# Third layer: the running sum of every second slot is formed in the PSUM bank by the Tensor engine and stored by the Scalar engine

A Trainium2 kernel in raw Bass, reviewed for correctness before it was run.

## The reference

~~~python
import numpy as np
import jax
import jax.numpy as jnp
def _softmax(x, axis=-1):
    return jax.nn.softmax(x, axis=axis)
def _gelu(x):
    return jax.nn.gelu(x, approximate=True)
def _silu(x):
    return jax.nn.silu(x)
def _sigmoid(x):
    return jax.nn.sigmoid(x)
def _layernorm(x, axis=-1, eps=1e-05):
    m = jnp.mean(x, axis=axis, keepdims=True)
    v = jnp.var(x, axis=axis, keepdims=True)
    return (x - m) / jnp.sqrt(v + eps)
def _scatter_add(tgt, idx, src, axis=0):
    return tgt.at[idx].add(src)
def _segment_sum(src, seg, n):
    return jax.ops.segment_sum(src, seg, n)
kernel_name = 'mk_gnn_resnorm_d2_gnn_r32_a4d7d7'
def setup_inputs(seed: int=0):
    np.random.seed(seed)
    _w = jnp.asarray
    def _rec_inputs():
        import jax
        import jax.numpy as jnp
        _gk = jax.random.key(seed)
        x = -0.0003713 + 1 * jax.random.normal(jax.random.fold_in(_gk, 1), (3125, 256), jnp.float32)
        _s = jax.random.randint(jax.random.fold_in(_gk, 2), (25000,), 0, 3125, jnp.int32)
        _d = jax.random.randint(jax.random.fold_in(_gk, 3), (25000,), 0, 3125, jnp.int32)
        _loop = jnp.arange(3125, dtype=jnp.int32)
        src = jnp.concatenate([_s, _d, _loop])
        dst = jnp.concatenate([_d, _s, _loop])
        _o = jnp.argsort(dst, stable=True)
        src = src[_o]
        dst = dst[_o]
        edge_attr_3 = -1.09012e-05 + 0.99985 * jax.random.normal(jax.random.fold_in(_gk, 11), (53125, 3), jnp.float32)
        return (x, src, dst, edge_attr_3)
    x, src, dst, edge_attr_3 = _rec_inputs()
    def _L0_gnn_setup():
        import jax, jax.numpy as jnp
        import numpy as np
        N = 50000
        E = 25000
        F_DIM = 256
        H = 4
        C = 64
        SLOPE = 0.2
        def gat_layer(x, src, dst, W, a_src, a_dst, bias, heads, out_ch):
            n = x.shape[0]
            xW = (x @ W).reshape(n, heads, out_ch)
            alpha_s = jnp.sum(xW * a_src, axis=-1)
            alpha_d = jnp.sum(xW * a_dst, axis=-1)
            e = jax.nn.leaky_relu(alpha_s[src] + alpha_d[dst], SLOPE)
            m = jax.ops.segment_max(e, dst, num_segments=n)
            w = jnp.exp(e - m[dst])
            z = jax.ops.segment_sum(w, dst, num_segments=n)
            alpha = w / z[dst]
            out = jax.ops.segment_sum(xW[src] * alpha[:, :, None], dst, num_segments=n)
            return out.reshape(n, heads * out_ch) + bias
        key = jax.random.key(seed)
        ks = jax.random.split(key, 11)
        s = 0.05
        return {'x': jax.random.normal(ks[0], (N, F_DIM), jnp.float32), 'edge_index': jax.random.randint(ks[1], (2, E), 0, N), 'W1': jax.random.normal(ks[2], (F_DIM, H * C), jnp.float32) * s, 'a_src1': jax.random.normal(ks[3], (H, C), jnp.float32) * s, 'a_dst1': jax.random.normal(ks[4], (H, C), jnp.float32) * s, 'b1': jnp.zeros((H * C,), jnp.float32), 'W2': jax.random.normal(ks[5], (H * C, F_DIM), jnp.float32) * s, 'a_src2': jax.random.normal(ks[6], (1, F_DIM), jnp.float32) * s, 'a_dst2': jax.random.normal(ks[7], (1, F_DIM), jnp.float32) * s, 'b2': jnp.zeros((F_DIM,), jnp.float32)}
    _L0_gnn_all = _L0_gnn_setup()
    _L0_gnn_in = {k: v for k, v in _L0_gnn_all.items() if k in ('W1', 'a_src1', 'a_dst1', 'b1', 'W2', 'a_src2', 'a_dst2', 'b2')}
    del _L0_gnn_all
    def _L1_gnn_setup():
        import jax, jax.numpy as jnp
        import numpy as np
        N = 50000
        E = 12500
        IN = 256
        H = 8
        D = 32
        EF = 3
        key = jax.random.key(seed)
        ks = jax.random.split(key, 8)
        x = jax.random.normal(ks[0], (N, IN), dtype=jnp.float32)
        edge_index = jax.random.randint(ks[1], (2, E), 0, N, dtype=jnp.int64)
        edge_attr = jax.random.normal(ks[2], (E, EF), dtype=jnp.float32)
        W = jax.random.normal(ks[3], (H * D, IN), dtype=jnp.float32) * np.float32(np.sqrt(2.0 / (IN + H * D)))
        a_src = jax.random.normal(ks[4], (H, D), dtype=jnp.float32) * np.float32(np.sqrt(2.0 / (H + D)))
        a_dst = jax.random.normal(ks[5], (H, D), dtype=jnp.float32) * np.float32(np.sqrt(2.0 / (H + D)))
        edge_W = jax.random.normal(ks[6], (H * D, EF), dtype=jnp.float32) * np.float32(np.sqrt(2.0 / (EF + H * D)))
        edge_b = jnp.zeros((H * D,), dtype=jnp.float32)
        bias = jnp.zeros((H * D,), dtype=jnp.float32)
        return {'x': x, 'W': W, 'a_src': a_src, 'a_dst': a_dst, 'edge_W': edge_W, 'edge_b': edge_b, 'bias': bias, 'edge_attr': edge_attr, 'edge_index': edge_index}
    _L1_gnn_all = _L1_gnn_setup()
    _L1_gnn_in = {k: v for k, v in _L1_gnn_all.items() if k in ('W', 'a_src', 'a_dst', 'edge_W', 'edge_b', 'bias')}
    del _L1_gnn_all
    return {'x': x, 'src': src, 'dst': dst, 'edge_attr_3': edge_attr_3, 'L0_gnn_W1': _L0_gnn_in['W1'], 'L0_gnn_a_src1': _L0_gnn_in['a_src1'], 'L0_gnn_a_dst1': _L0_gnn_in['a_dst1'], 'L0_gnn_b1': _L0_gnn_in['b1'], 'L0_gnn_W2': _L0_gnn_in['W2'], 'L0_gnn_a_src2': _L0_gnn_in['a_src2'], 'L0_gnn_a_dst2': _L0_gnn_in['a_dst2'], 'L0_gnn_b2': _L0_gnn_in['b2'], 'L1_gnn_W': _L1_gnn_in['W'], 'L1_gnn_a_src': _L1_gnn_in['a_src'], 'L1_gnn_a_dst': _L1_gnn_in['a_dst'], 'L1_gnn_edge_W': _L1_gnn_in['edge_W'], 'L1_gnn_edge_b': _L1_gnn_in['edge_b'], 'L1_gnn_bias': _L1_gnn_in['bias']}
def reference(x, src, dst, edge_attr_3, L0_gnn_W1, L0_gnn_a_src1, L0_gnn_a_dst1, L0_gnn_b1, L0_gnn_W2, L0_gnn_a_src2, L0_gnn_a_dst2, L0_gnn_b2, L1_gnn_W, L1_gnn_a_src, L1_gnn_a_dst, L1_gnn_edge_W, L1_gnn_edge_b, L1_gnn_bias):
    import jax
    import jax.numpy as jnp
    def _L0_gnn_ref(x, edge_index, W1, a_src1, a_dst1, b1, W2, a_src2, a_dst2, b2):
        import jax, jax.numpy as jnp
        import numpy as np
        N = 50000
        E = 25000
        F_DIM = 256
        H = 4
        C = 64
        SLOPE = 0.2
        def gat_layer(x, src, dst, W, a_src, a_dst, bias, heads, out_ch):
            n = x.shape[0]
            xW = (x @ W).reshape(n, heads, out_ch)
            alpha_s = jnp.sum(xW * a_src, axis=-1)
            alpha_d = jnp.sum(xW * a_dst, axis=-1)
            e = jax.nn.leaky_relu(alpha_s[src] + alpha_d[dst], SLOPE)
            m = jax.ops.segment_max(e, dst, num_segments=n)
            w = jnp.exp(e - m[dst])
            z = jax.ops.segment_sum(w, dst, num_segments=n)
            alpha = w / z[dst]
            out = jax.ops.segment_sum(xW[src] * alpha[:, :, None], dst, num_segments=n)
            return out.reshape(n, heads * out_ch) + bias
        loop = jnp.arange(N)
        src = jnp.concatenate([edge_index[0], loop])
        dst = jnp.concatenate([edge_index[1], loop])
        h = jax.nn.elu(gat_layer(x, src, dst, W1, a_src1, a_dst1, b1, H, C))
        return gat_layer(h, src, dst, W2, a_src2, a_dst2, b2, 1, F_DIM)
    def _L1_gnn_ref(x, W, a_src, a_dst, edge_W, edge_b, bias, edge_attr, edge_index):
        import jax, jax.numpy as jnp
        import numpy as np
        N = 50000
        E = 12500
        IN = 256
        H = 8
        D = 32
        EF = 3
        n = x.shape[0]
        h = (x @ W.T).reshape(n, H, D)
        src, dst = (edge_index[0], edge_index[1])
        h_src = h[src]
        h_dst = h[dst]
        alpha = jnp.einsum('ehd,hd->eh', h_src, a_src) + jnp.einsum('ehd,hd->eh', h_dst, a_dst)
        enc = jax.nn.relu(edge_attr @ edge_W.T + edge_b).reshape(-1, H, D)
        alpha = alpha + jnp.sum(enc * h_dst, axis=-1)
        alpha = jnp.where(alpha >= 0, alpha, 0.2 * alpha)
        amax = jax.ops.segment_max(alpha, dst, num_segments=n)
        ex = jnp.exp(alpha - amax[dst])
        denom = jax.ops.segment_sum(ex, dst, num_segments=n)
        attn = ex / jnp.maximum(denom[dst], 1e-10)
        out = jax.ops.segment_sum(h_src * attn[..., None], dst, num_segments=n)
        return out.reshape(n, H * D) + bias
    edge_index = jnp.stack([src, dst])
    x = _layernorm(x + _L0_gnn_ref(x, edge_index, L0_gnn_W1, L0_gnn_a_src1, L0_gnn_a_dst1, L0_gnn_b1, L0_gnn_W2, L0_gnn_a_src2, L0_gnn_a_dst2, L0_gnn_b2), axis=-1)
    x = _layernorm(x + _L1_gnn_ref(x, L1_gnn_W, L1_gnn_a_src, L1_gnn_a_dst, L1_gnn_edge_W, L1_gnn_edge_b, L1_gnn_bias, edge_attr_3, edge_index), axis=-1)
    return x
_drawn_inputs = setup_inputs
def setup_inputs(seed=0):
    import zlib
    import numpy as np
    out = dict(_drawn_inputs(seed))
    spreads = {'L0_gnn_b1': (0.0, 0.1),
     'L0_gnn_b2': (0.0, 0.1),
     'L1_gnn_edge_b': (0.0, 0.1),
     'L1_gnn_bias': (0.0, 0.1)}
    factors = {'L0_gnn_a_src1': 2.816, 'L0_gnn_a_dst1': 8.0, 'L0_gnn_a_src2': 8.0, 'L0_gnn_a_dst2': 31.93}
    for name, (base, spread) in spreads.items():
        noise = np.random.default_rng([zlib.crc32(name.encode()), seed]).standard_normal(out[name].shape)
        drawn = base * np.exp(spread * noise) if base else spread * noise
        out[name] = jnp.asarray(drawn.astype(out[name].dtype))
    for name, factor in factors.items():
        out[name] = (out[name] * factor).astype(out[name].dtype)
    return out
~~~

## The kernel before

This version passed the check below.

Parts that the change does not touch are left out, as marked.

~~~python
from contextlib import ExitStack
import concourse.bass as bass
from concourse import mybir
F32 = mybir.dt.float32
I32 = mybir.dt.int32
BF16 = mybir.dt.bfloat16
ALU = mybir.AluOpType
ACT = mybir.ActivationFunctionType
AX = mybir.AxisListType
P = 128
N = 3125
D = 256
E = 53125
BLOCKS = -(-N // P)
FULL = N // P
REST = N - FULL * P
TILES = -(-E // P)
SLOTS = TILES + BLOCKS - 1
B = 11
K = SLOTS // B
BPAD = 12
Q = SLOTS // 4
BIG = 1.0e30
RING = 3
EPS = 1e-5
SLOPE = 0.2
SEED = 4
GATHERS = ((0, 4), (4, 8), (8, B))
FACES = ((0, 2), (2, 4), (4, 6), (6, 8), (8, 10), (10, B))
G = len(FACES)
assert SLOTS == B * K and SLOTS == 4 * Q and Q <= P
HEADS = (4, 1, 8)
CH = tuple(D // h for h in HEADS)
COLS = (CH[0] + 2, CH[1] + 2, CH[2] + 1)
VALS = tuple(h * c for h, c in zip(HEADS, COLS))
ROW = tuple(v + h for v, h in zip(VALS, HEADS))
VMAX, RMAX = max(VALS), max(ROW)
SELF = (True, True, False)
META = tuple(h + 3 for h in HEADS)
EARLY = (1, 1, 4)
HOTS = ((0, 6), (6, B))
OWNER = ("VAVVAVAVVVV", "VAAAAAAAAAA", "AVAPVPPVPPA")
OWN = tuple({e: tuple(s for s in range(B) if o[s] == e) for e in "VAP"} for o in OWNER)
LEAD = (2, 2, 2)
TROW = 4
XPART = 4
PAIRS = (BLOCKS + 1) // 2
WORK = 6
PEN_F, PEN_B, PEN_L, PEN_R, START = range(5)
AT = (
    dict(tops2=1, links=3, finish=5, mask=6, scores=7, tops=10, hot=4, load=5,
         link=5, exp=7, weights=8, hotT=(3, 4), copy=8,
         endsT=2, cols=4, weightsT=7, hotP=(1, 2), adst=6, scoresT=9),
    dict(tops2=0, links=1, finish=5, mask=6, scores=7, tops=10, hot=3, load=8,
         link=2, exp=7, weights=7, hotT=(0, 1), copy=7,
         endsT=1, cols=4, weightsT=7, hotP=(0, 1), adst=5, scoresT=8),
    dict(tops2=0, links=2, finish=5, mask=10, scores=8, tops=10, hot=6, load=4,
         link=3, exp=6, weights=8, hotT=(2, 5), copy=9,
         endsT=1, cols=4, weightsT=7, hotP=(1, 4), adst=3, scoresT=9),
)
def faces(k):
    if k == 0:
        late = ((6, 0), (7, 1), (8, 2), (9, 3), (10, 4), (10, 5))
        return [(i, 2, i) for i in range(G)] + [(p, 3, i) for p, i in late]
    return [(p, k + 3, i) for i, p in enumerate((0, 2, 4, 6, 8, 9))] if k + 3 < K else []
class Batch:
# ... lines 67 to 71 left out
def gat_kernel(nc, x, src, dst, edge_attr, w1, as1, ad1, b1, w2, as2, ad2, b2, w3, as3, ad3, edge_w, edge_b, b3, out):
    ctx = ExitStack()
    with ctx:
        def sb(name, shape, dt=F32):
            return ctx.enter_context(nc.sbuf_tensor(name, shape, dt))
        def dram(name, shape, dt=F32):
            return nc.dram_tensor(name, shape, dt, kind="Internal").ap()
        def sem(name):
            return ctx.enter_context(nc.semaphore(name))
# ... lines 81 to 89 left out
        nodes = sb("nodes", [P, BLOCKS, D])
        sums = sb("sums", [P, BLOCKS * VMAX])
        late = sb("late", [P, (BLOCKS * 3 * D + RING * B * P) // 2])
        rows = sb("rows", [P, RING, B, RMAX])
        onehot = sb("onehot", [P, RING, B, P])
        onehotT = sb("onehotT", [P, RING, B * P], BF16)
        locb = sb("locb", [P, RING, B * P], BF16)
# ... lines 97 to 187 left out
        bank = [ctx.enter_context(nc.psum_tensor(f"bank{i}", [P, 512], F32)) for i in range(8)]
        ps_hot, ps_T, ps_e = bank[0], bank[1], bank[2]
        ps_hotb = [[bank[i][:, :].bitcast(BF16) for i in two] for two in ((0, 7), (0, 7), (0, 0))]
        AD, WT, QT, FAC = 0, 264, 352, 440
# ... lines 192 to 259 left out
        def weighted(eng, l, k, s):
            e = OWNER[l][s]
            before = sum(K * len(OWN[i][e]) for i in range(l))
            need(eng, {"V": "mulv", "A": "mula", "P": "mulp"}[e],
                 before + k * len(OWN[l][e]) + OWN[l][e].index(s) + 1)
        def sum_bank(l, t, s):
            return ps_sum[l][(t.k * B + s) % len(ps_sum[l])]
        def batches(eng, body):
            for k in range(K):
                body(Batch(k // RING, k % RING), K - k)
        def block_regs(eng, tag):
            return [[eng.alloc_register(f"{tag}{u}_{i}") for i in range(B)] for u in range(RING)]
        MARKS = {}
        block = ctx.enter_context(nc.Block())
        @block.vector
        def _(dve):
# ... lines 276 to 288 left out
            def ones_cols(l):
                H, V, C = HEADS[l], COLS[l], CH[l]
# ... lines 291 to 294 left out
            def products(l):
                H = HEADS[l]
# ... lines 297 to 418 left out
            for l in range(3):
                H, C, V, VV = HEADS[l], CH[l], COLS[l], VALS[l]
# ... lines 421 to 508 left out
                def hot(t, l=l):
# ... lines 510 to 515 left out
                    done(v.tensor_scalar(onehotT[:, t.u, :], locb[:, t.u, :], pidx[:, :], None, ALU.is_equal), "hot")
                def scores(t, l=l, H=H, VV=VV):
                    kk = l * K + t.k
                    n = 2 * H if SELF[l] else H
# ... lines 520 to 542 left out
                def tops(t, l=l, H=H):
                    kk = l * K + t.k
                    R = H * B
# ... lines 546 to 554 left out
                def tops2(t, l=l, H=H):
                    kk = l * K + t.k
                    R = H * B
# ... lines 558 to 561 left out
                def links(t, l=l, H=H):
                    kk = l * K + t.k
                    R = H * (B + 1)
# ... lines 565 to 573 left out
                def links2(t, l=l, H=H):
                    kk = l * K + t.k
                    R = H * (B + 1)
# ... lines 577 to 592 left out
                def finish_tops(t, l=l, H=H):
                    kk = l * K + t.k
                    R = H * B
# ... lines 596 to 606 left out
                def mask(t, l=l, H=H):
                    kk = l * K + t.k
                    R = H * B
                    need(dve, "exp", kk + 1)
                    done(v.tensor_tensor(expT[0:R, 1, :], expT[0:R, 1, :], flags[0:R, t.u, START, :], ALU.mult),
                         "mask")
                def rescale(t, left, l=l, H=H, V=V, VV=VV):
                    kk = l * K + t.k
                    if left > 1:
# ... lines 616 to 623 left out
                def mul(t, s, l=l, H=H, V=V):
# ... lines 625 to 628 left out
                    done(v.tensor_tensor(r, r, w.to_broadcast([P, H, n]), ALU.mult), "mulv")
                def add(t, s, l=l, VV=VV):
                    kk = l * K + t.k
                    b = dve.snap(regs[t.u][s], min_val=0, max_val=BLOCKS - 1)
# ... lines 633 to 647 left out
                def dot2(t, i):
# ... lines 649 to 651 left out
                    done(v.tensor_reduce(dots[:, t.u, lo:hi, :].rearrange("p s h -> p (s h)"),
                                         prod[:, i % 2, 0:(hi - lo) * D].rearrange("p (g c) -> p g c", c=CH[2]),
                                         AX.X, ALU.add), "dot")
                def bias_add(b, l=l):
                    if b == 0:
                        need(dve, "yTp", (1 if l == 0 else 3) * BLOCKS)
                    done(v.tensor_tensor(nodes[:, b, :], nodes[:, b, :], bias[:, 1 if l == 0 else 2, :], ALU.add), "biased")
                def load(t):
                    dve.load(regs[t.u], blk[0:1, bass.ds(t.k * BPAD, B)])
                def period(t, left, l=l):
                    n1, n2, n3, n4 = (t.after(i) for i in (1, 2, 3, 4))
                    rescale(t, left)
                    if l == 2 and t.k == 0:
                        hot(n3)
                    plan = faces(t.k) if l == 2 else []
                    for s in range(B):
                        if left > 1:
                            if s == AT[l]["tops2"]:
                                tops2(n1)
                            if s == AT[l]["links"]:
                                links(n1)
                                links2(n1)
                            if s == AT[l]["finish"]:
                                finish_tops(n1)
                            if s == AT[l]["mask"] and SELF[l]:
                                mask(n1)
                        if s + LEAD[l] in OWN[l]["V"]:
                            mul(t, s + LEAD[l])
                        if left > 1 and s + LEAD[l] - B in OWN[l]["V"]:
                            mul(n1, s + LEAD[l] - B)
                        if s == AT[l]["hot"]:
                            if l < 2 and left > 3:
                                hot(n3)
                            elif l == 2 and left > 4:
                                hot(n4)
                        if left > 1 and s == AT[l]["load"]:
                            load(n1)
                        now = [(k, i) for p, k, i in plan if p + 1 == s]
                        for k, i in now:
                            dot(Batch(k // RING, k % RING), i)
                        if left > 2:
                            if s == AT[l]["scores"]:
                                scores(n2)
                            if s == AT[l]["tops"]:
                                tops(n2)
                        add(t, s)
                        if left <= 2 and l != 1:
                            i = (2 - left) * B + s
                            bias_add(i)
                            if i + 2 * B < BLOCKS:
                                bias_add(i + 2 * B)
                        for k, i in now:
                            dot2(Batch(k // RING, k % RING), i)
                    for p, k, i in plan:
                        if p == B - 1:
                            dots_of(Batch(k // RING, k % RING), i)
                kk = l * K
                run = runs[0:1, 0, 0:H * (B + 1)].rearrange("p (h s) -> p h s", h=H)
                if l:
                    need(dve, "link", kk)
                ch(v.memset(runs[:, :, :], -BIG))
                if l:
                    need(dve, "rdrop", kk)
                    ch(v.memset(ends[:, :, :], -BIG))
                t0, t1, t2 = (Batch(0, k) for k in range(3))
                def dots_of(t, *groups):
                    for i in groups:
# ... lines 719 to 721 left out
                if l == 0:
                    dve.wait_ge(s_flag, 16 * 5)
                    ch(v.memset(sums[:, :], 0.0))
                hot(t1)
                hot(t2)
# ... lines 727 to 748 left out
                if l:
                    dve.wait_ge(p_pool, 23 if l == 1 else 24)
                load(t0)
                batches(dve, period)
            def residual2(b):
# ... lines 754 to 772 left out
        def _(sp):
# ... lines 774 to 805 left out
            for l in range(3):
                H = HEADS[l]
# ... lines 808 to 818 left out
                def meta(t, l=l, H=H):
# ... lines 820 to 822 left out
                    for h in range(H):
                        sp.dma_start(flags[h * B:(h + 1) * B, t.u, :, :].rearrange("p t e -> p (t e)"),
                                     flags_d[bass.ds(t.k * B, B), :]).then_inc(s_meta[l][t.u], 16)
                    for i, at in ((0, 1), (1, 0)):
                        row = chain_d[i:i + 1, bass.ds(t.k * B, B)]
                        sp.dma_start(chain[0:1, t.u, i, 0:H, at:at + B],
                                     row.unsqueeze(1).to_broadcast([1, H, B])).then_inc(s_meta[l][t.u], 16)
                    sp.dma_start(carry[:, t.u, :], carry_d[bass.ds(t.k * B, 1), :, :].rearrange("a r e -> (a r) e")).then_inc(s_meta[l][t.u], 16)
                def write(b, u, l=l):
                    need(sp, "tval", l * BLOCKS + b + 1)
# ... lines 833 to 867 left out
        def _(pool):
# ... lines 869 to 876 left out
            g.memset(misc[:, 48:64], -2.0).then_inc(p_pool, 1)
            g.memset(ident[:, :], 0.0).then_inc(p_pool, 1)
            g.iota(iota[:, :], [[1, P]], base=0, channel_multiplier=0,
                   allow_small_or_imprecise_dtypes=True).then_inc(p_pool, 1)
            g.iota(siota, [[B, K], [1, BPAD]], base=0, channel_multiplier=0,
                   allow_small_or_imprecise_dtypes=True).then_inc(p_pool, 1)
            g.iota(siota2, [[1, SLOTS]], base=0, channel_multiplier=0,
                   allow_small_or_imprecise_dtypes=True).then_inc(p_pool, 1)
            g.iota(misc[:, 0:1], [[0, 1]], base=0, channel_multiplier=1,
                   allow_small_or_imprecise_dtypes=True).then_inc(p_pool, 1)
            g.iota(misc[:, 4:8], [[Q, 4]], base=0, channel_multiplier=1,
                   allow_small_or_imprecise_dtypes=True).then_inc(p_pool, 1)
            g.memset(eps[:, :], EPS)
            g.memset(ones[:, :], 1.0).then_inc(p_pool, 1)
# ... lines 891 to 929 left out
            for l in range(3):
                base = l * BLOCKS
                if l == 1:
                    pool.wait_ge(s_flag, 16 * 5)
                    g.memset(attrT[:, :, :], 1.0).then_inc(p_pool, 1)
                    H, C, V = HEADS[0], COLS[0], CH[0]
# ... lines 936 to 966 left out
                if l:
                    need(pool, "selfz", l)
                    need(pool, "selfa" if l == 1 else "self2", BLOCKS)
                    g.memset(sums[:, :], 0.0).then_inc(p_pool, 1)
                if l == 2:
                    need(pool, "h1", BLOCKS)
                table_written(pool, l)
                def gather(t, l=l):
                    old = not isinstance(t.j, int) or t.k >= RING
                    for lo, hi in GATHERS:
                        if old:
                            need_apart(pool, ("agg", (t.k + (l * K - 3)) * B + hi))
                        for s in range(lo, hi):
                            g.indirect_dma_start(out=rows[:, t.u, s, 0:ROW[l]], out_offset=None, in_=table[l],
                                                 in_offset=bass.IndirectOffsetOnAxis(ap=index_all[:, t.k * B + s:t.k * B + s + 1], axis=0)
                                                 ).then_inc(s_rows[l][t.u], 16)
                for k in range(RING):
                    gather(Batch(0, k))
                def mul(t, s, l=l):
                    H, V = HEADS[l], COLS[l]
                    n = V - 1 if SELF[l] else V
                    need(pool, "w", l * K + t.k + 1)
                    r = rows[:, t.u, s, 0:H * V].rearrange("p (h c) -> p h c", h=H)[:, :, 0:n]
                    w = wgt[:, t.u, 0:H * B].rearrange("p (h s) -> p h s", h=H)[:, :, s:s + 1]
                    done(g.tensor_tensor(r, r, w.to_broadcast([P, H, n]), ALU.mult), "mulp")
# ... lines 992 to 997 left out
            def scale2(b):
                need(pool, "sum", BLOCKS + b + 1 - WORK)
                a = sums[:, b * VALS[2]:(b + 1) * VALS[2]].rearrange("p (h c) -> p h c", h=8)[:, :, 0:CH[2]]
                done(g.tensor_tensor(work[:, b % WORK, 0:D].rearrange("p (h c) -> p h c", h=8), a,
                                     qz[:, 2, b, :].unsqueeze(2).to_broadcast([P, 8, CH[2]]), ALU.mult), "scl")
            need(pool, "selfr", 3)
            for b in range(BLOCKS):
                scale2(b)
        @block.scalar
        def _(act):
            s_passed[act] = sem("s_passed_act")
            a = nc.scalar
            def fetch(i):
                lo, hi = i * XPART, (i + 1) * XPART
                nc.scalar.dma_start(nodes[:, lo:hi, :], x[lo * P:hi * P, :].rearrange("(b p) f -> p b f", p=P)
                                    ).then_inc(s_x[i], 16)
                if hi == FULL:
                    nc.scalar.dma_start(nodes[0:REST, FULL, :], x[FULL * P:N, :]).then_inc(s_x[i], 16)
            fetch(0)
            act.wait_ge(s_dst, 32)
            act.wait_ge(s_w0, 16)
            act.wait_ge(p_pool, 5)
            fetch(1)
            seeded(act, "link hotT scp rscale exp w mula enc yT tval ex h2 std norm2")
            for l in range(3):
                H, C, V = HEADS[l], CH[l], COLS[l]
                base = l * BLOCKS
                def exponent(b):
                    need(act, "e7", b + 1)
                    need(act, "e8", b - 2)
                    done(a.activation(expo[:, b % 3, :], work3[:, b % 3, :], ACT.Exp), "ex")
                def turned(b, base=base):
                    need(act, "yp", base + b - 2)
                    need(act, "yTp", base + b + 1)
                    done(a.copy(yT[:, b % 3, :, :].rearrange("p c n -> p (c n)"), ps_yT[b % 2][:, 0:2 * P]), "yT")
                def store(b, l=l, H=H, C=C, V=V, base=base):
                    need(act, "yp", base + b + 1)
                    if b >= TROW:
                        act.wait_ge(s_tab[l][b % TROW], 16 * (b // TROW))
                    row, y = trow[:, b % TROW, :], ps_y[b % 2]
                    a.copy(ntab[:, b, 0:2 * H], y[:, D:D + 2 * H])
                    if l == 2:
                        need(act, "h1", b - 3)
                        a.copy(hnode3[:, b, 0, :], y[:, 0:D])
                    a.copy(row[:, H * V:H * V + H], y[:, D:D + H])
                    done(a.copy(row[:, 0:H * V].rearrange("p (h c) -> p h c", h=H)[:, :, 0:C],
                                y[:, 0:D].rearrange("p (h c) -> p h c", h=H)), "tval")
                def deviation(blocks, first):
# ... lines 1046 to 1048 left out
                def split2(b):
                    need(act, "h1", b + 1)
                    done(a.copy(hnode3[:, b, 1, :], hdiff[:, b % 3, :]), "h2")
                act.wait_ge(p_pool, 14)
                if l == 2:
# ... lines 1054 to 1057 left out
                if l == 0:
                    def more(b):
                        if b % XPART == 0 and (b // XPART + 2) * XPART < FULL:
                            fetch(b // XPART + 2)
                    in_step((more, 0), (turned, 1), (store, 0))
# ... lines 1063 to 1069 left out
                else:
                    in_step((lambda b: b % 2 == 0 and deviation(twos[b // 2], 0), 4), (turned, 1), (store, 0),
                            (split2, -3))
                def hotT(t, g, l=l):
                    kk = l * K + t.k
                    lo, hi = HOTS[g]
                    need(act, "hotp", 2 * kk + g + 1)
                    need(act, "agg", (kk - 2) * B)
                    done(a.copy(onehot[:, t.u, lo:hi, :].rearrange("p s e -> p (s e)"),
                                ps_hotb[l][g][:, 0:(hi - lo) * P]), "hotT")
                def scores(t, l=l, H=H):
                    kk = l * K + t.k
                    n = 2 if SELF[l] else 1
                    need(act, "scT", kk + 1)
                    done(a.copy(scoreT[0:H * B, 0:n, :].rearrange("p a e -> p (a e)"),
                                ps_T[0:H * B, 0:n * P]), "scp")
                def link(t, l=l, H=H):
# ... lines 1087 to 1089 left out
                    for i in range(2):
                        r = a.copy(linkrow[0:1, i, 0:H * B].rearrange("p (h s) -> p h s", h=H),
                                   runs[0:1, i, 0:H * (B + 1)].rearrange("p (h s) -> p h s", h=H)[:, :, i:i + B])
                    done(r, "link")
# ... lines 1094 to 1096 left out
                    need(act, "fac", kk)
                    done(a.activation(scale[0:1, 0:H], drop[0:1, 0:H], ACT.Exp), "rscale")
                def expw(t, l=l, H=H):
                    kk = l * K + t.k
                    n = 2 if SELF[l] else 1
                    need(act, "diff", kk + 1)
                    done(a.activation(expT[0:H * B, 0:n, :], expT[0:H * B, 0:n, :], ACT.Exp), "exp")
                def weights(t, l=l, H=H, V=V):
                    kk = l * K + t.k
                    need(act, "wp", kk + 1)
                    if SELF[l]:
                        a.copy(rows[:, t.u, :, 0:H * V].rearrange("p s (h c) -> p h s c", h=H)[:, :, :, V - 1],
                               ps_e[:, QT:QT + H * B].rearrange("p (h s) -> p h s", h=H))
                    done(a.copy(wgt[:, t.u, 0:H * B], ps_e[:, WT:WT + H * B]), "w")
                def mul(t, s, l=l, H=H, V=V):
                    need(act, "w", l * K + t.k + 1)
                    n = V - 1 if SELF[l] else V
                    for h in range(H):
                        r = rows[:, t.u, s, h * V:h * V + n]
                        i = a.activation(r, r, ACT.Copy, scale=wgt[:, t.u, h * B + s:h * B + s + 1])
                    done(i, "mula")
                def encode(t, i):
                    n = t.k * G + i
                    w = (FACES[i][1] - FACES[i][0]) * D
                    need(act, "facep", n + 1)
                    need(act, "dot", n - 1)
                    done(a.activation(prod[:, i % 2, 0:w], ps_enc[:, 0:w], ACT.Relu), "enc")
                def period(t, left, l=l):
                    n1, n2 = t.after(1), t.after(2)
                    plan = faces(t.k) if l == 2 else []
                    for s in range(B):
                        if left > 1:
                            if s == AT[l]["link"]:
                                link(n1)
                                rescale(n1)
                            if s == AT[l]["exp"]:
                                expw(n1)
                            if s == AT[l]["weights"]:
                                weights(n1)
                        if left > 2 and s == AT[l]["copy"]:
                            scores(n2)
                        for p, k, i in plan:
                            if p == s:
                                encode(Batch(k // RING, k % RING), i)
                        if s + LEAD[l] in OWN[l]["A"]:
                            mul(t, s + LEAD[l])
                        if left > 1 and s + LEAD[l] - B in OWN[l]["A"]:
                            mul(n1, s + LEAD[l] - B)
                        if left > 2 and s in AT[l]["hotT"]:
                            hotT(n2, AT[l]["hotT"].index(s))
                def encodes(t, *groups):
                    for i in groups:
                        encode(t, i)
                t0, t1 = Batch(0, 0), Batch(0, 1)
                if l < 2:
                    for t in (t0, t1):
                        for g in range(2):
                            hotT(t, g)
                    for f in (scores, link, rescale, expw, weights):
                        f(t0)
                else:
                    encodes(t0, *range(G))
                    scores(t0)
                    hotT(t0, 0)
                    encodes(t1, 0)
                    hotT(t0, 1)
                    encodes(t1, 1)
                    link(t0)
                    rescale(t0)
                    hotT(t1, 0)
                    encodes(t1, 2)
                    expw(t0)
                    hotT(t1, 1)
                    encodes(t1, 3)
                    weights(t0)
                for s in range(LEAD[l]):
                    if s in OWN[l]["A"]:
                        mul(t0, s)
                if l == 2:
                    encodes(t1, 4, 5)
                scores(t1)
                batches(act, period)
            for j in range(PAIRS + 1):
                if j < PAIRS:
# ... lines 1181 to 1186 left out
        def _(pe):
            s_passed[pe] = sem("s_passed_pe")
            m = nc.tensor
            seeded(pe, "hotp ad scT endp fac col wp agg facep encp yTp yp")
            regs = block_regs(pe, "blk_pe")
            pe.wait_ge(p_pool, 21)
            def boundaries():
                pe.wait_ge(p_dve, MARKS["COUNT_DONE"])
                m.matmul(ps_e[0:BLOCKS - 1, 0:1], counts, ones[:, :], start=True, stop=True).then_inc(p_pe, 1)
            def slot_blocks():
                pe.wait_ge(p_dve, MARKS["GT_DONE"])
                m.matmul(ps_T[0:1, 0:K * BPAD], ones[0:BLOCKS - 1, :], slot_gt, start=True, stop=True).then_inc(p_pe, 1)
                for c in range(4):
                    m.matmul(ps_hot[0:Q, c:c + 1], slot_gt2[:, c * Q:(c + 1) * Q], ones[0:BLOCKS - 1, :],
                             start=True, stop=True).then_inc(p_pe, 1)
            def turn_w3():
                pe.wait_ge(p_dve, MARKS["TILE_DONE"])
                pe.wait_ge(s_w, 32)
                for c in range(2):
                    for o in range(2):
                        m.transpose(bank[0][:, c * D + o * P:c * D + (o + 1) * P], w3in[:, o, c * P:(c + 1) * P],
                                    ident[:, :]).then_inc(p_pe, 1)
            def neighbours():
                pe.wait_ge(p_dve, MARKS["KEY_DONE"])
                for i, (near, far, col) in enumerate(((-1, Q - 1, 0), (1, 1 - Q, 1))):
                    edge = (lastx, firstx)[i]
                    o = ps_e[0:Q, 8 + 4 * i:12 + 4 * i]
                    m.matmul(o, wide_id[0:Q, P + near:P + near + Q], edge[:, 1 - col:5 - col], start=True, stop=False
                             ).then_inc(p_pe, 1)
                    m.matmul(o, wide_id[0:Q, P + far:P + far + Q], edge[:, col:4 + col], start=False, stop=True
                             ).then_inc(p_pe, 1)
            def sources():
                pe.wait_ge(p_dve, MARKS["SRC_DONE"])
                for c in range(4):
                    m.transpose(bank[7][:, c * Q:(c + 1) * Q], srcf[:, c, :], ident[0:Q, 0:Q]).then_inc(p_pe, 1)
            between = {6: boundaries, 7: slot_blocks, 10: turn_w3, 16: neighbours, 17: sources}
            for l in range(3):
                H, C, V, VV = HEADS[l], CH[l], COLS[l], VALS[l]
# ... lines 1225 to 1263 left out
                def adst(t, l=l, H=H):
# ... lines 1265 to 1269 left out
                    for s in range(B):
                        b = pe.snap(regs[t.u][s], min_val=0, max_val=BLOCKS - 1)
                        r = m.matmul(ps_e[:, AD + s * 24:AD + (s + 1) * 24], onehotT[:, t.u, s * P:(s + 1) * P],
                                     dtab3[:, bass.ds(b, 1), :, :].rearrange("p a i n -> p (a i n)"),
                                     start=True, stop=True)
                    done(r, "ad")
                def scoresT(t, l=l, H=H):
                    kk = l * K + t.k
                    need_apart(pe, ("sc", kk + 1), ("diff", kk))
                    for i in range(2 if SELF[l] else 1):
                        r = m.transpose(ps_T[0:H * B, i * P:(i + 1) * P], score[:, i, 0:H * B], ident[:, :])
                    done(r, "scT")
                def endsT(t, l=l, H=H):
                    kk = l * K + t.k
                    need_apart(pe, ("top", kk + 1))
                    for i, e in enumerate((P - 1, 0)):
                        r = m.transpose(ps_row[:, i * 8 * B:i * 8 * B + H * B], top[0:H * B, 2, e:e + 1],
                                        ident[0:H * B, 0:H * B])
                    done(r, "endp")
                def cols(t, l=l, H=H):
                    kk = l * K + t.k
                    need_apart(pe, ("link", kk + 1))
                    for i in range(2):
                        r = m.matmul(ps_col[0:H * B, i:i + 1], linkrow[0:1, i, 0:H * B], ones[0:1, :], start=True, stop=True)
                    done(r, "col")
                def factor(t, l=l, H=H):
                    kk = l * K + t.k
                    need(pe, "rscale", kk + 1)
                    need(pe, "resc", kk)
                    need(pe, "w", kk)
                    need(pe, "sc1", kk + 1)
                    m.matmul(ps_e[:, FAC:FAC + H], carry[:, t.u, :], scale[:, 0:H],
                             start=True, stop=True).then_inc(ev["fac"], 1)
                def weightsT(t, l=l, H=H):
                    kk = l * K + t.k
                    need_apart(pe, ("exp", kk + 1), ("w", kk))
                    m_ = m.transpose(ps_e[:, WT:WT + H * B], expT[0:H * B, 0, :], ident[0:H * B, 0:H * B])
                    if SELF[l]:
                        need_apart(pe, ("mask", kk + 1))
                        m_ = m.transpose(ps_e[:, QT:QT + H * B], expT[0:H * B, 1, :], ident[0:H * B, 0:H * B])
                    done(m_, "wp")
                def sum_slot(t, s, l=l, VV=VV):
                    i = (l * K + t.k) * B + s
                    if s == 0:
                        need(pe, "hotT", 2 * (l * K + t.k) + 2)
                    weighted(pe, l, t.k, s)
                    need(pe, "add", i + 1 - len(ps_sum[l]))
                    done(m.matmul(sum_bank(l, t, s)[:, 0:VV], onehot[:, t.u, s, :], rows[:, t.u, s, 0:VV],
                                  start=True, stop=True), "agg")
                def encode(t, i):
                    n = t.k * G + i
                    if i == 0:
                        pe.wait_ge(s_early[2][t.u], (t.j + 1) * 16 * EARLY[2])
                        need(pe, "hot", 2 * K + t.k + 1)
                    need(pe, "enc", n)
                    lo, hi = FACES[i]
                    for s in range(lo, hi):
                        r = m.matmul(ps_enc[:, (s - lo) * D:(s - lo + 1) * D], attrT[:, t.u, s * P:(s + 1) * P],
                                     edgew3[:, :], start=True, stop=True)
                    done(r, "facep")
                    need(pe, "prod", n - 1)
                    for s in range(lo, hi):
                        b = pe.snap(regs[t.u][s], min_val=0, max_val=BLOCKS - 1)
                        for j in range(3):
                            r = m.matmul(ps_hdst[i % 2][:, (s - lo) * D:(s - lo + 1) * D],
                                         onehotT[:, t.u, s * P:(s + 1) * P],
                                         hnode3[:, bass.ds(b, 1), j, :].rearrange("p a f -> p (a f)"),
                                         start=(j == 0), stop=(j == 2))
                    done(r, "encp")
                def load(t):
                    pe.load(regs[t.u], blk[0:1, bass.ds(t.k * BPAD, B)])
                def small(t, s, left, l=l):
                    n1, n2 = t.after(1), t.after(2)
                    if left > 1:
                        if s == AT[l]["endsT"]:
                            endsT(n1)
                        if s == AT[l]["cols"]:
                            cols(n1)
                            factor(n1)
                        if s == AT[l]["weightsT"]:
                            weightsT(n1)
                    if left > 2:
                        if s in AT[l]["hotP"]:
                            hot(n2, AT[l]["hotP"].index(s))
                        if s == AT[l]["adst"]:
                            adst(n2)
                        if s == AT[l]["scoresT"]:
                            scoresT(n2)
                def period(t, left, l=l):
                    n3, n4 = t.after(3), t.after(4)
                    if left > 3 and l < 2:
                        load(n3)
                    for s in range(B):
                        if l == 2:
                            small(t, s, left)
                        sum_slot(t, s)
                        if l < 2:
                            small(t, s, left)
                            continue
                        if t.k == 0 and s == 5:
                            load(n3)
                        for p, k, i in faces(t.k):
                            if p == s:
                                encode(Batch(k // RING, k % RING), i)
                        if left > 4 and s == B - 1:
                            load(n4)
                need(pe, "tad", l + 1)
                t0, t1, t2 = (Batch(0, k) for k in range(3))
                if l < 2:
                    for t in (t0, t1):
                        for g in range(2):
                            hot(t, g)
                    for t in (t0, t1, t2):
                        load(t)
                    adst(t0)
                    for f in (scoresT, endsT, cols, factor):
                        f(t0)
                    adst(t1)
                    weightsT(t0)
                    scoresT(t1)
                else:
                    need(pe, "h3", BLOCKS)
                    pe.wait_ge(s_parts, 16 * 21)
                    load(t0)
                    for i in range(G):
                        encode(t0, i)
                    adst(t0)
                    scoresT(t0)
                    load(t1)
                    hot(t0, 0)
                    encode(t1, 0)
# ... lines 1401 to 1413 left out
                    scoresT(t1)
                    load(t2)
                batches(pe, period)
_INS = ("x", "src", "dst", "edge_attr_3", "L0_gnn_W1", "L0_gnn_a_src1", "L0_gnn_a_dst1", "L0_gnn_b1", "L0_gnn_W2",
        "L0_gnn_a_src2", "L0_gnn_a_dst2", "L0_gnn_b2", "L1_gnn_W", "L1_gnn_a_src", "L1_gnn_a_dst", "L1_gnn_edge_W",
        "L1_gnn_edge_b", "L1_gnn_bias")
def kernel(**inputs):
    import numpy as np
    import concourse.bacc as bacc
    from concourse.bass_utils import run_bass_kernel_spmd
    nc = bacc.Bacc("TRN2", target_bir_lowering=False, num_devices=1)
    arrays, args = {}, []
    for name in _INS:
        a = np.ascontiguousarray(inputs[name])
        arrays[f"in_{name}"] = a
        args.append(nc.dram_tensor(f"in_{name}", a.shape, mybir.dt.from_np(a.dtype), kind="ExternalInput").ap())
    out = nc.dram_tensor("out", (N, D), F32, kind="ExternalOutput").ap()
# ... lines 1431 to 1434 left out
~~~

## The change

In the edge-feature layer the Vector engine adds every slot's aggregate to `sums`, and the change takes five of the eleven adds per batch off it. For slots 1, 3, 5, 7 and 9 the Tensor engine multiplies the block's running sum by the identity into the bank that already holds the slot's aggregate. The Scalar engine then copies the finished total back over that block of `sums`. Both kinds of slot count on the same `agg` and `add` events, so bank reuse and later waits keep their arithmetic.

~~~diff
--- before.py
+++ after.py
@@ -41,8 +41,9 @@
 HOTS = ((0, 6), (6, B))
 OWNER = ("VAVVAVAVVVV", "VAAAAAAAAAA", "AVAPVPPVPPA")
 OWN = tuple({e: tuple(s for s in range(B) if o[s] == e) for e in "VAP"} for o in OWNER)
 LEAD = (2, 2, 2)
+INBANK = ((), (), (1, 3, 5, 7, 9))
 TROW = 4
 XPART = 4
 PAIRS = (BLOCKS + 1) // 2
 WORK = 6
@@ -693,9 +694,10 @@
                             if s == AT[l]["scores"]:
                                 scores(n2)
                             if s == AT[l]["tops"]:
                                 tops(n2)
-                        add(t, s)
+                        if s not in INBANK[l]:
+                            add(t, s)
                         if left <= 2 and l != 1:
                             i = (2 - left) * B + s
                             bias_add(i)
                             if i + 2 * B < BLOCKS:
@@ -1018,10 +1020,11 @@
             act.wait_ge(s_w0, 16)
             act.wait_ge(p_pool, 5)
             fetch(1)
             seeded(act, "link hotT scp rscale exp w mula enc yT tval ex h2 std norm2")
+            regs = block_regs(act, "blk_act")
             for l in range(3):
-                H, C, V = HEADS[l], CH[l], COLS[l]
+                H, C, V, VV = HEADS[l], CH[l], COLS[l], VALS[l]
                 base = l * BLOCKS
                 def exponent(b):
                     need(act, "e7", b + 1)
                     need(act, "e8", b - 2)
@@ -1114,8 +1117,15 @@
                     for h in range(H):
                         r = rows[:, t.u, s, h * V:h * V + n]
                         i = a.activation(r, r, ACT.Copy, scale=wgt[:, t.u, h * B + s:h * B + s + 1])
                     done(i, "mula")
+                def place(t, s, l=l, VV=VV):
+                    i = (l * K + t.k) * B + s
+                    b = act.snap(regs[t.u][s], min_val=0, max_val=BLOCKS - 1)
+                    need(act, "agg", i + 1)
+                    done(a.copy(sums[:, bass.ds(b * VV, VV)], sum_bank(l, t, s)[:, 0:VV]), "add")
+                def load(t):
+                    act.load(regs[t.u], blk[0:1, bass.ds(t.k * BPAD, B)])
                 def encode(t, i):
                     n = t.k * G + i
                     w = (FACES[i][1] - FACES[i][0]) * D
                     need(act, "facep", n + 1)
@@ -1124,8 +1134,12 @@
                 def period(t, left, l=l):
                     n1, n2 = t.after(1), t.after(2)
                     plan = faces(t.k) if l == 2 else []
                     for s in range(B):
+                        if s - 1 in INBANK[l]:
+                            place(t, s - 1)
+                        if l == 2 and left > 1 and s == AT[l]["load"] + 1:
+                            load(n1)
                         if left > 1:
                             if s == AT[l]["link"]:
                                 link(n1)
                                 rescale(n1)
@@ -1155,8 +1169,9 @@
                     for f in (scores, link, rescale, expw, weights):
                         f(t0)
                 else:
                     encodes(t0, *range(G))
+                    load(t0)
                     scores(t0)
                     hotT(t0, 0)
                     encodes(t1, 0)
                     hotT(t0, 1)
@@ -1313,10 +1328,19 @@
                     if s == 0:
                         need(pe, "hotT", 2 * (l * K + t.k) + 2)
                     weighted(pe, l, t.k, s)
                     need(pe, "add", i + 1 - len(ps_sum[l]))
-                    done(m.matmul(sum_bank(l, t, s)[:, 0:VV], onehot[:, t.u, s, :], rows[:, t.u, s, 0:VV],
-                                  start=True, stop=True), "agg")
+                    alone = s not in INBANK[l]
+                    r = m.matmul(sum_bank(l, t, s)[:, 0:VV], onehot[:, t.u, s, :], rows[:, t.u, s, 0:VV],
+                                 start=True, stop=alone)
+                    if alone:
+                        done(r, "agg")
+                def sum_before(t, s, l=l, VV=VV):
+                    i = (l * K + t.k) * B + s
+                    b = pe.snap(regs[t.u][s], min_val=0, max_val=BLOCKS - 1)
+                    need(pe, "add", i)
+                    done(m.matmul(sum_bank(l, t, s)[:, 0:VV], ident[:, :], sums[:, bass.ds(b * VV, VV)],
+                                  start=False, stop=True), "agg")
                 def encode(t, i):
                     n = t.k * G + i
                     if i == 0:
                         pe.wait_ge(s_early[2][t.u], (t.j + 1) * 16 * EARLY[2])
@@ -1370,8 +1394,10 @@
                             load(n3)
                         for p, k, i in faces(t.k):
                             if p == s:
                                 encode(Batch(k // RING, k % RING), i)
+                        if s in INBANK[l]:
+                            sum_before(t, s)
                         if left > 4 and s == B - 1:
                             load(n4)
                 need(pe, "tad", l + 1)
                 t0, t1, t2 = (Batch(0, k) for k in range(3))
~~~

## The check

The check is the build for the chip, then a run in the instruction-level simulator with its race detector on. The run must end, and the outputs must be finite and agree with the reference within bounds. The ways it can end:

A. it passes
B. a data race: two accesses to the same memory (SBUF, PSUM or DRAM) that nothing orders, a PSUM bank conflict among them
C. a semaphore race: a wait that different increments can meet, or an increment or clear that is not ordered with a wait and can change what the wait sees
D. deadlock or hang: instructions wait on each other for ever, whether the build finds the cycle, the simulator stops, or the run times out
E. NaN or inf turns up in an output or on the way
F. wrong values: finite, but they differ from the reference by more than the check allows
G. a read of memory that was never written or still holds another tile's data, or an access out of bounds
H. the build refuses the kernel: no space, an operand or instruction that the hardware rules do not allow, or a check of the builder such as low-precision accumulation
I. the chip stops the program with an error

## The review, before the run

**Block registers on the Tensor engine (least trusted).** `sum_before` picks the running sum with `pe.snap(regs[t.u][s], ...)`. That is right only if `regs[t.u]` holds batch t's blocks while period t runs.

- In layer 2 the PE `period` ends with `if left > 4 and s == B - 1: load(n4)`. At the end of period k-1 this loads batch k+3 into ring entry (k+3) % 3, which is entry k % 3.
- The loads run ahead on purpose. `faces(k)` schedules `encode` of batch k+3 during period k, and `encode` snaps the same registers.
- In period 0 the load is `if t.k == 0 and s == 5: load(n3)`, placed before the new `sum_before` call. Only slots 1 and 3 see batch 0; slots 5, 7 and 9 see batch 3.
- K is 40. Periods 1 to 36 all read the blocks of batch k+3. Periods 37 to 39 are right, because the last load happens in period 35 and brings batch 39.

Before the change nothing in a layer-2 period used `regs[t.u]` for the current batch: `sum_slot` needs no block, `adst` uses n2, and `encode` uses k+3 (batch 2 early in period 0).

**Effect in numbers.** There are 440 slots over 25 blocks, about 17.6 per block. Three batches are 33 slots, so the block read is one or two ahead and normally still zero from the Pool memset. The bank then holds only this slot's aggregate.

The Scalar engine's registers are correct: `load(t0)` in the prologue, then `load(n1)` at s = 5. `place` therefore overwrites the true block and erases what earlier slots put there. Edges are sorted by destination, so a node's edges lie in one or two slots. Most nodes of a block lose numerator and denominator together. With a floor on the denominator, as the reference has, the result is finite and wrong. Without one, a zero denominator gives inf or NaN. That code is not shown, but padded rows of the last block already have no edges, so a floor is likely.

**`sums` and `add` across engines.** `place(i)` follows `agg` i+1. That follows `need(pe, "add", i)`, so every earlier add is complete. The reverse direction, Vector `add(i+1)` after `place(i)`, depends on the hidden body of `add`. With two sum banks, `sum_slot(i+1)` waits only for `add` >= i, which does not cover `place(i)`.

The Vector page of the Trainium skill says a same-engine read-after-write needs a semaphore. The kernel follows this elsewhere: the Scalar `mul` waits on its own `w`. Consecutive adds hit one block, so a wait on `add` for all earlier slots probably exists. If so, all `add` increments form one chain. If not, this is a data race, and the bank-reuse wait could be met by the wrong increment.

**Counts.** Each slot still raises `agg` once: `done` is skipped on the first matmul and made on the second. Each slot raises `add` once, from one engine or the other. Safe.

**PSUM group.** `start=True, stop=alone`, then `start=False, stop=True`, on the same columns. Only `encode` comes between, on other tensors. The PSUM page's rule about clearing bits is kept.

**Order of waits.** `place(t, s - 1)` opens Scalar step s. `sum_before(s - 1)` needs only the Vector add of slot s-2. Muls have lead 2, and weights, link and exp sit earlier. No cycle found. Slot 9 is placed at s = 10, inside the period.

**First read of `sums` by PE.** The add of slot 0 comes after `dve.wait_ge(p_pool, 24)`, so the memset is ordered. Safe.

**Operands and numerics.** `ident` and `sums` are fp32, 264 columns fit a bank, and dynamic offsets on the moving operand already exist. An identity product is no less precise than the existing one-hot product.

**Registers on Scalar.** 33 registers, the same pattern as the other two engines. `blk` was written two layers earlier.

Chances: A 3, B 14, C 7, D 3, E 10, F 60, G 1, H 2, I 0.
Forecast: F

## The result

The version gave wrong values.

~~~text
output 0 (3125, 256): relative error 3.814e-01 (under 2e-2 is asked for); farthest at (841, 93): -1.2997066974639893 for 1.7867506742477417
~~~

## The repair

A later version passed the same check. Against the failing version:

~~~diff
--- before.py
+++ after.py
@@ -262,20 +262,20 @@
             e = OWNER[l][s]
             before = sum(K * len(OWN[i][e]) for i in range(l))
             need(eng, {"V": "mulv", "A": "mula", "P": "mulp"}[e],
                  before + k * len(OWN[l][e]) + OWN[l][e].index(s) + 1)
         def sum_bank(l, t, s):
             return ps_sum[l][(t.k * B + s) % len(ps_sum[l])]
         def batches(eng, body):
             for k in range(K):
                 body(Batch(k // RING, k % RING), K - k)
-        def block_regs(eng, tag):
-            return [[eng.alloc_register(f"{tag}{u}_{i}") for i in range(B)] for u in range(RING)]
+        def block_regs(eng, tag, ring=RING):
+            return [[eng.alloc_register(f"{tag}{u}_{i}") for i in range(B)] for u in range(ring)]
         MARKS = {}
         block = ctx.enter_context(nc.Block())
         @block.vector
         def _(dve):
             s_passed[dve] = sem("s_passed_dve")
             v = nc.vector
             seeded(dve, "hot sc1 sc2 sc3 sc top0 topf top ends0 ends1 ends2 runl runr rnew rdrop seg1 seg diff mask "
                         "resc mulv add prod dot tad biased h3 selfq selfz selfr e5 e6 e7 e8 sum stat aggr rst shf norm")
             regs = block_regs(dve, "blk_dve")
@@ -1197,19 +1197,19 @@
                 for b in twos[j - 1] if j else ():
                     need(act, "shf", j)
                     done(a.activation(nodes[:, b, :], nodes[:, b, :], ACT.Identity, bias=shift[:, b:b + 1],
                                       scale=rstd[:, b:b + 1]), "norm2")
         @block.tensor
         def _(pe):
             s_passed[pe] = sem("s_passed_pe")
             m = nc.tensor
             seeded(pe, "hotp ad scT endp fac col wp agg facep encp yTp yp")
-            regs = block_regs(pe, "blk_pe")
+            regs = block_regs(pe, "blk_pe", RING + 1)
             pe.wait_ge(p_pool, 21)
             def boundaries():
                 pe.wait_ge(p_dve, MARKS["COUNT_DONE"])
                 m.matmul(ps_e[0:BLOCKS - 1, 0:1], counts, ones[:, :], start=True, stop=True).then_inc(p_pe, 1)
             def slot_blocks():
                 pe.wait_ge(p_dve, MARKS["GT_DONE"])
                 m.matmul(ps_T[0:1, 0:K * BPAD], ones[0:BLOCKS - 1, :], slot_gt, start=True, stop=True).then_inc(p_pe, 1)
                 for c in range(4):
                     m.matmul(ps_hot[0:Q, c:c + 1], slot_gt2[:, c * Q:(c + 1) * Q], ones[0:BLOCKS - 1, :],
@@ -1277,19 +1277,19 @@
                                         identb[:, :])
                     done(r, "hotp")
                 def adst(t, l=l, H=H):
                     kk = l * K + t.k
                     need(pe, "hot", kk + 1)
                     need(pe, "w", kk - 1)
                     need(pe, "resc", kk - 1)
                     need(pe, "sc1", kk)
                     for s in range(B):
-                        b = pe.snap(regs[t.u][s], min_val=0, max_val=BLOCKS - 1)
+                        b = pe.snap(regs[t.k % (RING + 1)][s], min_val=0, max_val=BLOCKS - 1)
                         r = m.matmul(ps_e[:, AD + s * 24:AD + (s + 1) * 24], onehotT[:, t.u, s * P:(s + 1) * P],
                                      dtab3[:, bass.ds(b, 1), :, :].rearrange("p a i n -> p (a i n)"),
                                      start=True, stop=True)
                     done(r, "ad")
                 def scoresT(t, l=l, H=H):
                     kk = l * K + t.k
                     need_apart(pe, ("sc", kk + 1), ("diff", kk))
                     for i in range(2 if SELF[l] else 1):
                         r = m.transpose(ps_T[0:H * B, i * P:(i + 1) * P], score[:, i, 0:H * B], ident[:, :])
@@ -1330,44 +1330,44 @@
                     weighted(pe, l, t.k, s)
                     need(pe, "add", i + 1 - len(ps_sum[l]))
                     alone = s not in INBANK[l]
                     r = m.matmul(sum_bank(l, t, s)[:, 0:VV], onehot[:, t.u, s, :], rows[:, t.u, s, 0:VV],
                                  start=True, stop=alone)
                     if alone:
                         done(r, "agg")
                 def sum_before(t, s, l=l, VV=VV):
                     i = (l * K + t.k) * B + s
-                    b = pe.snap(regs[t.u][s], min_val=0, max_val=BLOCKS - 1)
+                    b = pe.snap(regs[t.k % (RING + 1)][s], min_val=0, max_val=BLOCKS - 1)
                     need(pe, "add", i)
                     done(m.matmul(sum_bank(l, t, s)[:, 0:VV], ident[:, :], sums[:, bass.ds(b * VV, VV)],
                                   start=False, stop=True), "agg")
                 def encode(t, i):
                     n = t.k * G + i
                     if i == 0:
                         pe.wait_ge(s_early[2][t.u], (t.j + 1) * 16 * EARLY[2])
                         need(pe, "hot", 2 * K + t.k + 1)
                     need(pe, "enc", n)
                     lo, hi = FACES[i]
                     for s in range(lo, hi):
                         r = m.matmul(ps_enc[:, (s - lo) * D:(s - lo + 1) * D], attrT[:, t.u, s * P:(s + 1) * P],
                                      edgew3[:, :], start=True, stop=True)
                     done(r, "facep")
                     need(pe, "prod", n - 1)
                     for s in range(lo, hi):
-                        b = pe.snap(regs[t.u][s], min_val=0, max_val=BLOCKS - 1)
+                        b = pe.snap(regs[t.k % (RING + 1)][s], min_val=0, max_val=BLOCKS - 1)
                         for j in range(3):
                             r = m.matmul(ps_hdst[i % 2][:, (s - lo) * D:(s - lo + 1) * D],
                                          onehotT[:, t.u, s * P:(s + 1) * P],
                                          hnode3[:, bass.ds(b, 1), j, :].rearrange("p a f -> p (a f)"),
                                          start=(j == 0), stop=(j == 2))
                     done(r, "encp")
                 def load(t):
-                    pe.load(regs[t.u], blk[0:1, bass.ds(t.k * BPAD, B)])
+                    pe.load(regs[t.k % (RING + 1)], blk[0:1, bass.ds(t.k * BPAD, B)])
                 def small(t, s, left, l=l):
                     n1, n2 = t.after(1), t.after(2)
                     if left > 1:
                         if s == AT[l]["endsT"]:
                             endsT(n1)
                         if s == AT[l]["cols"]:
                             cols(n1)
                             factor(n1)
                         if s == AT[l]["weightsT"]:
~~~

## Which parts matter

Each of these was run through the same check:

- only the part of the repair at lines 1286 to 1286 (from `b = pe.snap(regs[t.u][s], min_val=0, max_val=BLOCKS - 1)`) of the failing version: was refused by the build ("IndexError: list index out of range /   line 270, in batches: body(Batch(k // RING, k % RING), K - k) /   line 1391, in period: small(t, s, left)")
- only the part of the repair at lines 1339 to 1339 (from `b = pe.snap(regs[t.u][s], min_val=0, max_val=BLOCKS - 1)`) of the failing version: was refused by the build ("IndexError: list index out of range /   line 1442, in _: batches(pe, period) /   line 270, in batches: body(Batch(k // RING, k % RING), K - k)")
- only the part of the repair at lines 1356 to 1356 (from `b = pe.snap(regs[t.u][s], min_val=0, max_val=BLOCKS - 1)`) of the failing version: was refused by the build ("IndexError: list index out of range /   line 1442, in _: batches(pe, period) /   line 270, in batches: body(Batch(k // RING, k % RING), K - k)")
- only the part of the repair at lines 1364 to 1364 (from `pe.load(regs[t.u], blk[0:1, bass.ds(t.k * BPAD, B)])`) of the failing version: was refused by the build ("IndexError: list index out of range /   line 1442, in _: batches(pe, period) /   line 270, in batches: body(Batch(k // RING, k % RING), K - k)")
- the repair without its part at lines 1206 to 1206 (from `regs = block_regs(pe, "blk_pe")`) of the failing version: was refused by the build ("IndexError: list index out of range /   line 1442, in _: batches(pe, period) /   line 270, in batches: body(Batch(k // RING, k % RING), K - k)")
- the repair without its part at lines 1339 to 1339 (from `b = pe.snap(regs[t.u][s], min_val=0, max_val=BLOCKS - 1)`) of the failing version: gave wrong values ("output 0 (3125, 256): relative error 3.609e-01 (under 2e-2 is asked for); farthest at (3047, 29): -0.5084372758865356 for -3.602632522583008")

## Why

**The fault.** `sum_before` reads the running sum of the wrong block. It takes the block from

`b = pe.snap(regs[t.u][s], min_val=0, max_val=BLOCKS - 1)`

with `t.u` equal to k % RING and RING = 3. In layer 2 that register entry has, in most periods, already been reused when period k runs.

**Order of loads.** The layer-2 period of the Tensor engine ends with `if left > 4 and s == B - 1:` and `load(n4)`. At the end of period k-1 this loads batch k+3 into entry (k+3) % 3, which is entry k % 3. `encode` needs it so early, because `faces(k)` lets it work on batch k+3 during period k.

In period 0, `load(n3)` at s == 5 stands before the `sum_before` call, so only slots 1 and 3 see batch 0.

**Count.** TILES is 416, SLOTS is 440 and K is 40. Slots 5, 7 and 9 of period 0 and all five in-bank slots of periods 1 to 36 read an entry loaded for batch k+3. That is 3 + 180 = 183 of 200. Periods 37 to 39 are right, because the last load, in period 35, brings batch 39.

**What the numbers become.** The block read belongs to a slot 33 slots later. With about 17.6 slots per block it is normally one or two blocks ahead, still zero from the memset. The bank then holds little more than this slot's aggregate.

The Scalar engine has its own registers, loaded one batch ahead, so `place` picks the true block. It copies over it with `a.copy(sums[:, bass.ds(b * VV, VV)], ...)`, erasing what earlier slots had summed. The result is finite and wrong: "relative error 3.814e-01".

Neither the register bounds nor the race detector objects. The stale index is a legal block, and `need(pe, "add", i)` has every earlier add finished.

**The repair.** It gives the Tensor engine RING + 1 = 4 entries, indexed by `t.k % (RING + 1)`. Batches k to k+3 then have an entry each. `load(n4)` refills entry k % 4 only at the end of period k, after its last `sum_before` at slot 9. This cures the fault.

The run of the repair without line 1339 shows that a wrong index in `sum_before` alone is enough: it still "gave wrong values", 3.609e-01. There the loads go to k % 4 while `sum_before` reads k % 3. The two agree only when k mod 12 is 0, 1 or 2.

The edits in `adst` and `encode` mend nothing of their own, since their batches were still resident in the old ring. They follow the new index. The larger allocation is needed: without line 1206 the build fails with "IndexError: list index out of range", because `t.k % 4` reaches 3 in a list of three. The four runs of single lines fail on that same error, so they say nothing about values.

**Not settled.** The repair without the `adst`, `encode` or `load` edit is not run. The denominator code is not shown, so why no NaN arose, and the exact figure at (841, 93), are not derived.

## On a chip

The chip would give wrong sums too: the register loads and the reads that use them stand in one engine's program, and the stale value is a legal block index, so neither timing nor a checker is involved. This rests on the code; no run on a chip is shown.

## The review in hindsight

The forecast of F was right, and for the cause that the repair confirms. The deciding step set the new reader against the existing prefetch: "At the end of period k-1 this loads batch k+3 into ring entry (k+3) % 3, which is entry k % 3." It then noted that before the change "nothing in a layer-2 period used `regs[t.u]` for the current batch". That explains why the old version passed with the same early load.

Following the value to its effect, a block still zero that is read and then the true block overwritten by `place`, is what pointed to wrong values. NaN was put lower because a floor on the denominator seemed likely, and a race because a wait in `add` did; neither piece of code is shown.

The doubt about the order between `place` and the Vector `add` was fair, since the body of `add` is left out. The repair passed under the race detector with the `add` and `agg` waits of the change untouched, so the doubt is answered by a run.

## What to carry to other kernels

When a change adds a reader of a ring of registers or buffers, list every batch the ring must hold at that moment, from the oldest batch still to be read to the furthest prefetch, and compare that count with the ring size. Here the new reader needed batch k while the loads were already at k+3, so three entries were one too few. A stale block index within bounds need not raise an error or a race report; here the comparison of values showed it. When the ring grows, its allocation, its load and all its readers must change index together.
